# A change to a kernel

A Trainium2 kernel in raw Bass. Each change is traced through the code before it is run; then its result is given, and at the end why.

## The inputs

From the reference program:

~~~python
kernel_name = 'mk_gnn_resnorm_d4_gnn_r8_561e7b'
~~~

The reference program's inputs, by name, type and shape:

~~~text
x: float32 [12500, 16]
src: int32 [412500]
dst: int32 [412500]
edge_attr_16: float32 [412500, 16]
edge_type_8: int32 [412500]
L0_gnn_edge_emb: float32 [8, 256]
L0_gnn_w_ih: float32 [48, 16]
L0_gnn_w_hh: float32 [48, 16]
L0_gnn_b_ih: float32 [48]
L0_gnn_b_hh: float32 [48]
L1_gnn_We: float32 [16, 256]
L1_gnn_be: float32 [256]
L1_gnn_bias: float32 [16]
L2_gnn_W1: float32 [8, 16, 16]
L2_gnn_root1: float32 [16, 16]
L2_gnn_b1: float32 [16]
L2_gnn_W2: float32 [8, 16, 16]
L2_gnn_root2: float32 [16, 16]
L2_gnn_b2: float32 [16]
L3_gnn_W1: float32 [64, 32]
L3_gnn_b1: float32 [64]
L3_gnn_W2: float32 [16, 64]
L3_gnn_b2: float32 [16]
~~~

## The kernel

This version passes the check below. Parts that the changes do not touch are left out, as marked.

~~~python
from contextlib import ExitStack, contextmanager
import concourse.bass as bass
import concourse.mybir as mybir
import numpy as np
F32, I32, BF16 = mybir.dt.float32, mybir.dt.int32, mybir.dt.bfloat16
ALU = mybir.AluOpType
ACT = mybir.ActivationFunctionType
AX = mybir.AxisListType
P = 128
N_NODES = 12500
N_EDGES = 412500
D = 16
TYPES = 8
BLOCKS = -(-N_NODES // P)
# ... lines 15 to 23 left out
G = 4
# ... lines 25 to 30 left out
HID = 64
EPS = 1e-5
BOUNDED = "a block's range ends with the last tile, and a step or two of pads follow"
def memory(nc, ctx):
    m = type("Memory", (), {})()
    m.dma_sem = lambda name: ctx.enter_context(nc.semaphore(name))
    sb = lambda name, shape, dt=F32: ctx.enter_context(nc.sbuf_tensor(name, shape, dt))
    m.src_i = sb("src_i", [P, TILES], I32)
    m.dst_f = sb("dst_f", [P, TILES])
    m.type_b = sb("type_b", [P, TILES], BF16)
    m.src_lo = sb("src_lo", [P, TILES], BF16)
    m.src_hi = sb("src_hi", [P, TILES], BF16)
    m.dst_hi = sb("dst_hi", [P, TILES], BF16)
    m.x = sb("x", [P, BLOCKS, XW])
    m.r = sb("r", [P, BLOCKS, 4 * D])
    m.cnt = sb("cnt", [P, BLOCKS, TYPES])
    m.icnt = sb("icnt", [P, BLOCKS, TYPES])
# ... lines 48 to 59 stand in the diff
    m.zeros = sb("zeros", [P, 384])
    m.steps = sb("steps", [1, BLOCKS + 2], I32)
    m.last = sb("last", [1, BLOCKS], I32)
    m.tile0 = sb("tile0", [1, BLOCKS], I32)
    m.w0a = sb("w0a", [P, 4 * D])
    m.w0x = sb("w0x", [XW, 4 * D])
    m.w1a = sb("w1a", [P, D])
    m.w1b = sb("w1b", [P, D])
# ... lines 68 to 71 left out
    m.w3n = sb("w3n", [XW, 2 * HID])
    m.w3e = sb("w3e", [D, 2 * HID])
    m.w3v = sb("w3v", [2 * HID, 2 * D])
# ... lines 75 to 77 left out
def stage_semaphores(nc, prefix):
    with ExitStack() as ctx:
        used = []
        def sem(name):
            used.append(ctx.enter_context(nc.semaphore(f"{prefix}_{name}")))
            return used[-1]
        yield sem
        with nc.Block() as block:
            @block.sync
            def _(sp):
                for s in used:
                    sp.sem_clear(s)
def load_and_constants(nc, m, a, tables):
    with ExitStack() as ctx:
        sb = lambda name, shape, dt=F32: ctx.enter_context(nc.sbuf_tensor(name, shape, dt))
        pb = lambda name, shape: ctx.enter_context(nc.psum_tensor(name, shape, F32))
        sem = ctx.enter_context(stage_semaphores(nc, "load"))
# ... lines 95 to 105 left out
        ends = sb("ends", [P, 2, BLOCKS])
# ... lines 107 to 117 left out
        rows_ready, cols_in_psum, cols_taken, w0_in_psum, ends_ready, ends_in_psum, span_ready, span_in_psum = (
            sem(n) for n in ("rows_ready", "cols_in_psum", "cols_taken", "w0_in_psum", "ends_ready", "ends_in_psum",
# ... lines 120 to 122 left out
        with nc.Block() as block:
            @block.sync
            def _(sp):
# ... lines 126 to 175 left out
            def _(act):
# ... lines 177 to 179 left out
                def group(j):
# ... lines 181 to 183 left out
                    nc.scalar.copy(m.type_b[:, bass.ds(j * P, P)], ps_t[2][:, :]).then_inc(cols_taken, 1)
# ... lines 185 to 188 left out
            def _(pool):
                g = nc.gpsimd
                small = dict(allow_small_or_imprecise_dtypes=True)
                g.memset(m.ident[:, :], 0.0).then_inc(masks_zeroed, 1)
                g.memset(m.upper[:, :], 1.0).then_inc(masks_zeroed, 1)
                g.memset(m.lower[:, :], 1.0).then_inc(masks_zeroed, 1)
                pool.wait_ge(masks_zeroed, 3)
                g.affine_select(out=m.ident[:, :], in_=m.ident[:, :], compare_op=ALU.not_equal, fill=1.0, base=0,
                                pattern=[[-1, P]], channel_multiplier=1).then_inc(consts_made, 1)
                g.affine_select(out=m.upper[:, :], in_=m.upper[:, :], compare_op=ALU.is_gt, fill=0.0, base=0,
                                pattern=[[1, P]], channel_multiplier=-1).then_inc(consts_made, 1)
                g.affine_select(out=m.lower[:, :], in_=m.lower[:, :], compare_op=ALU.is_gt, fill=0.0, base=0,
                                pattern=[[-1, P]], channel_multiplier=1).then_inc(consts_made, 1)
                g.iota(m.iota[:, :], [[1, P]], base=0, channel_multiplier=0, **small)
# ... lines 203 to 208 stand in the diff
                g.iota(tnum[:, :], [[P, LOAD_GROUPS]], base=1, channel_multiplier=1, **small)
                g.iota(tback[:, :], [[-P, LOAD_GROUPS]], base=int(T_BIG), channel_multiplier=-1, **small)\
                    .then_inc(consts_made, 1)
            @block.tensor
            def _(pe):
                pe.wait_ge(consts_made, 4)
                with pe.Fori(0, LOAD_GROUPS) as j:
                    pe.wait_ge(rows_ready, j + 1)
                    pe.wait_ge(cols_taken, j)
                    for n in range(3):
                        last = nc.tensor.transpose(ps_t[n][:, :], row[n][:, :], m.ident[:, :])
# ... lines 220 to 222 left out
                pe.wait_ge(ends_ready, 1)
                nc.tensor.transpose(ps_e[0:BLOCKS, 0, :], ends[:, 0, :], m.ident[:, :])
                nc.tensor.transpose(ps_e[0:BLOCKS, 1, :], ends[:, 1, :], m.ident[:, :]).then_inc(ends_in_psum, 1)
# ... lines 226 to 231 left out
            def _(dve):
                v = nc.vector
                count = [0]
                def link(ins):
                    count[0] += 1
                    ins.then_inc(dve_step, 1)
                    dve.wait_ge(dve_step, count[0])
# ... lines 239 to 246 left out
                v.memset(m.zeros[:, :], 0.0)
                v.memset(m.x3[:, :, :], 0.0)
                v.memset(m.w0a[:, :], 0.0)
                dve.wait_ge(ids_in, 16 * 9)
                with dve.Fori(0, LOAD_GROUPS) as j:
                    dve.wait_ge(cols_in_psum, j)
                    for n in range(3):
                        last = v.tensor_copy(row[n][:, :], raw[n][:, bass.ds(j, 1), :])
                    last.then_inc(rows_ready, 1)
# ... lines 256 to 261 stand in the diff
                link(v.tensor_scalar(tmin[:, :], tmin[:, :], float(P), None, ALU.subtract))
                v.tensor_tensor(has[:, :, :], per_tile(tmin), per_block(m.first), ALU.is_lt)
                link(v.tensor_tensor(has2[:, :, :], per_tile(tmax), per_block(m.first), ALU.is_ge))
                link(v.tensor_tensor(has[:, :, :], has[:, :, :], has2[:, :, :], ALU.mult))
                link(v.tensor_tensor(has2[:, :, :], has[:, :, :], per_tile(tnum), ALU.mult))
                link(v.tensor_reduce(ends[:, 0, :], has2[:, :, :], AX.X, ALU.max))
                link(v.tensor_tensor(has2[:, :, :], has[:, :, :], per_tile(tback), ALU.mult))
                v.tensor_reduce(ends[:, 1, :], has2[:, :, :], AX.X, ALU.max).then_inc(ends_ready, 1)
# ... lines 270 to 272 left out
                link(v.tensor_reduce(span[:, 0:2], ps_e[0:BLOCKS, :, :], AX.X, ALU.max))
                link(v.tensor_scalar(span[:, 2:3], span[:, 1:2], -1.0, T_BIG, ALU.mult, ALU.add))
                link(v.tensor_scalar(span[:, 2:3], span[:, 2:3], float(REAL_TILES - 1), None, ALU.min))
                link(v.tensor_scalar(span[:, 0:1], span[:, 0:1], float(REAL_TILES), None, ALU.min))
                link(v.tensor_tensor(span[:, 3:4], span[:, 0:1], span[:, 2:3], ALU.subtract))
# ... lines 278 to 296 left out
def edge_pass(nc, m, name, table, by_attr=None, count=False, by_count=None, out_degree=False, weights=(), width=D):
# ... lines 298 to 300 left out
    with ExitStack() as ctx:
        sb = lambda n, shape, dt=F32: ctx.enter_context(nc.sbuf_tensor(f"{name}_{n}", shape, dt))
        pb = lambda n, shape: ctx.enter_context(nc.psum_tensor(f"{name}_{n}", shape, F32))
        sem = ctx.enter_context(stage_semaphores(nc, name))
# ... lines 305 to 307 left out
        sel = sb("sel", [P, G, P])
        outer = sb("outer", [P, G, cols + TYPES])
        node_row = sb("node_row", [P, P])
# ... lines 311 to 316 left out
        acc = pb("acc", [P, cols + (TYPES if count else 0)])
# ... lines 318 to 326 left out
        idx_ready, used, summed = sem("idx_ready"), sem("used"), sem("summed")
        landed = [m.dma_sem(f"{name}_landed{k}") for k in range(G)]
        attr_in = [m.dma_sem(f"{name}_attr_in{k}") for k in range(G)] if by_attr is not None else []
        row_made, block_summed, own_made, own_turned, turned_out, multiplied = (
            sem(n) for n in ("row_made", "block_summed", "own_made", "own_turned", "turned_out", "multiplied"))
        masked, ones_made, passed, sp_passed = sem("masked"), sem("ones_made"), sem("passed"), sem("sp_passed")
        def block_range(eng, b):
            i0 = eng.value_load(m.steps[0:1, bass.ds(b, 1)], min_val=0, max_val=1 << 20)
# ... lines 335 to 338 left out
        def tile(t0, i, i0, k=0, n=1, tiles=TILES):
# ... lines 340 to 343 left out
        with nc.Block() as block:
            @block.scalar
            def _(act):
# ... lines 347 to 354 left out
                def one_block(b):
                    i0, i1 = block_range(act, b)
                    t0 = first_tile(act, b)
                    with act.Fori(i0, i1) as i:
                        for k in range(G):
                            act.wait_ge(used, i * G + k + 1)
                            nc.scalar.copy(idx[:, slot(i, k)], m.src_i[:, tile(t0, i, i0, k)]).then_inc(idx_ready, 1)
# ... lines 362 to 372 left out
            def _(pool):
                n_steps = pool.value_load(m.steps[0:1, BLOCKS:BLOCKS + 1], min_val=1, max_val=1 << 20)
                with pool.Fori(0, n_steps, turn) as i:
                    for s in range(turn):
                        for k in range(G):
                            at = s * G + k
                            pool.wait_ge(landed[k], (i + s) * 16)
                            pool.sem_inc(passed, 1)
                            pool.wait_ge(idx_ready, i * G + at + 1)
                            pool.sem_inc(passed, 1)
# ... lines 383 to 386 left out
            if by_attr is not None:
                @block.sync
                def _(sp):
                    rows = by_attr.rearrange("(t p) f -> p t f", p=P)
                    with sp.Fori(0, BLOCKS) as b:
                        i0, i1 = block_range(sp, b)
                        t0 = first_tile(sp, b)
                        with sp.Fori(i0, i1) as i:
                            for k in range(G):
                                sp.wait_ge(attr_in[k], i * 16)
                                sp.sem_inc(sp_passed, 1)
                                sp.wait_ge(used, i * G + k + 1)
                                sp.sem_inc(sp_passed, 1)
# ... lines 400 to 402 left out
            def _(pe):
# ... lines 404 to 409 left out
                def one_block(b, before):
                    i0, i1 = block_range(pe, b)
                    zero = m.zeros[:, 0:acc.shape[1]]
                    nc.tensor.matmul(acc[:, :], m.zeros[:, 0:P], zero, start=True, stop=False, skip_group_check=True)
                    with pe.Fori(i0, i1) as i:
                        for k in range(G):
                            pe.wait_ge(used, i * G + k + 1 + RING)
                            if out_degree:
                                nc.tensor.matmul(hist[:, :], lo1[:, k, :], hi1[:, k, :], start=False, stop=False,
                                                 skip_group_check=True)
                            nc.tensor.matmul(acc[:, :], sel[:, k, :], outer[:, k, 0:acc.shape[1]], start=False,
                                             stop=False, skip_group_check=True).then_inc(summed, 1)
                    nc.tensor.matmul(acc[:, :], m.zeros[:, 0:P], zero, start=False, stop=True,
                                     skip_group_check=True).then_inc(block_summed, 1)
# ... lines 424 to 436 left out
                if out_degree:
                    nc.tensor.matmul(hist[:, :], zb[:, :], zb[:, 0:BLOCKS], start=False, stop=True,
                                     skip_group_check=True).then_inc(multiplied, 1)
            @block.vector
            def _(dve):
# ... lines 442 to 447 left out
                dve.sem_inc(used, RING)
                dve.sem_inc(summed, G)
                with dve.Fori(0, BLOCKS) as b:
                    i0, i1 = block_range(dve, b)
                    t0 = first_tile(dve, b)
                    v.tensor_scalar(node_row[:, :], m.iota[:, :], m.first[:, bass.ds(b, 1)], None,
                                    ALU.add).then_inc(row_made, 1)
                    with dve.Fori(i0, i1) as i:
                        dve.wait_ge(row_made, b + 1)
                        if out_degree:
                            dve.wait_ge(summed, i * G + 1)
                            v.tensor_scalar(mask[:, bass.ds((i & 1) * G, G)], m.dst_hi[:, tile(t0, i, i0, 0, G)], m.iota_blk[:, bass.ds(b, 1)],
                                            None, ALU.is_equal).then_inc(masked, 1)
                        for k in range(G):
                            dve.wait_ge(summed, i * G + k + 1)
# ... lines 463 to 475 left out
                            if attr is not None:
                                dve.wait_ge(attr_in[k], (i + 1) * 16)
                                v.tensor_tensor(out, attr[:, slot(i, k), :].squeeze(1).unsqueeze(2).to_broadcast([P, wide, D]),
                                                feats, ALU.mult).then_inc(used, 1)
                            else:
                                kinds = m.type_of_col[:, :].rearrange("p (w f) -> p w f", f=D)
                                v.scalar_tensor_tensor(out, kinds, m.type_b[:, tile(t0, i, i0, k)], feats,
                                                       ALU.is_equal, ALU.mult).then_inc(used, 1)
# ... lines 484 to 486 left out
                    dve.wait_ge(block_summed, b + 1)
                    if count:
                        v.tensor_copy(m.cnt[:, at, :].squeeze(1), acc[:, cols:cols + TYPES])
                    if by_count is not None:
                        v.tensor_tensor(own[:, 0:cols].rearrange("p (w f) -> p w f", f=D),
                                        acc[:, 0:cols].rearrange("p (w f) -> p w f", f=D),
                                        by_count[:, at, :].squeeze(1).unsqueeze(2).to_broadcast([P, TYPES, D]),
                                        ALU.mult).then_inc(own_made, 1)
                    else:
                        v.tensor_copy(own[:, 0:cols], acc[:, 0:cols]).then_inc(own_made, 1)
# ... lines 497 to 499 left out
def node_pass(nc, m, name, body, table_out=None):
    with ExitStack() as ctx:
        sb = lambda n, shape, dt=F32: ctx.enter_context(nc.sbuf_tensor(f"{name}_{n}", shape, dt))
        sem = ctx.enter_context(stage_semaphores(nc, name))
        tmp = [sb(f"tmp{n}", [P, BLOCKS, D]) for n in range(4)]
        one = [sb(f"one{n}", [P, BLOCKS]) for n in range(2)]
        step, to_act, from_act, x_ready = (sem(n) for n in ("step", "to_act", "from_act", "x_ready"))
        x_out = m.dma_sem(f"{name}_x_out")
        asked = []
        with nc.Block() as block:
            @block.vector
            def _(dve):
                v = nc.vector
                count = [0]
                def link(ins):
                    count[0] += 1
                    ins.then_inc(step, 1)
                    dve.wait_ge(step, count[0])
                def on_act(ins, func, out, in_):
                    ins.then_inc(to_act, 1)
# ... lines 520 to 533 left out
                v.tensor_tensor(out, y, per_node(one[1]), ALU.mult).then_inc(x_ready, 1)
            @block.scalar
            def _(act):
# ... lines 537 to 540 left out
            def _(sp):
# ... lines 542 to 545 left out
def relu_pass(nc, m, table_out):
    h_ready, h_out = m.dma_sem("h_ready"), m.dma_sem("h_out")
    with nc.sbuf_tensor("h_keep", [P, BLOCKS, D], F32) as keep, nc.Block() as block:
        @block.vector
        def _(dve):
# ... lines 551 to 555 left out
        def _(sp):
# ... lines 557 to 559 left out
def degree_pass(nc, m, table3, sums):
    with ExitStack() as ctx:
        sem = ctx.enter_context(stage_semaphores(nc, "degree"))
        step, to_act, from_act = (sem(n) for n in ("step", "to_act", "from_act"))
# ... lines 564 to 567 left out
        with nc.Block() as block:
            @block.vector
            def _(dve):
                v = nc.vector
                v.memset(wide_zero[:, :], 0.0).then_inc(zero_ready, 1)
                v.tensor_reduce(t[:, :], m.cnt[:, :, :], AX.X, ALU.add).then_inc(step, 1)
                dve.wait_ge(step, 1)
                v.tensor_tensor(t[:, :], t[:, :], m.deg[:, :], ALU.add).then_inc(step, 1)
                dve.wait_ge(step, 2)
                v.tensor_scalar(t[:, :], t[:, :], 1e-5, None, ALU.max).then_inc(to_act, 1)
                dve.wait_ge(from_act, 1)
                v.reciprocal(m.deg[:, :], m.deg[:, :]).then_inc(step, 1)
                dve.wait_ge(step, 3)
                v.tensor_copy(m.x3[:, :, D:D + 1].squeeze(2), m.deg[:, :])
                v.tensor_copy(m.x3[:, :, 0:D], m.x[:, :, 0:D]).then_inc(step, 1)
            @block.scalar
            def _(act):
                act.wait_ge(to_act, 1)
                nc.scalar.activation(m.deg[:, :], t[:, :], ACT.Sqrt).then_inc(from_act, 1)
            @block.sync
            def _(sp):
                sp.wait_ge(zero_ready, 1)
                for s in sums:
                    sp.dma_start(s.rearrange("(p b) f -> p (b f)", p=P), wide_zero[:, :]).then_inc(out_done, 16)
                sp.wait_ge(step, 4)
                sp.dma_start(table3.rearrange("(b p) f -> p b f", p=P), m.x3[:, :, :]).then_inc(out_done, 16)
                sp.wait_ge(out_done, 16 * (len(sums) + 1))
# ... lines 595 to 612 stand in the diff
        hid = sb("hid", [P, G, P])
        v_sb = sb("v_sb", [P, G, 2, D])
        xx = sb("xx", [P, G, 2, D])
        prods = sb("prods", [P, G, 7, D])
        dots = sb("dots", [P, G, 7])
        inv = sb("inv", [P, G, 2])
        q = sb("q", [P, G, 4])
        t2 = sb("t2", [P, G, 2])
# ... lines 621 to 645 stand in the diff
            return eng.value_load(m.steps[0:1, bass.ds(b, 1)], min_val=0, max_val=1 << 20)
        def last_step(eng, b):
            return eng.value_load(m.last[0:1, bass.ds(b, 1)], min_val=0, max_val=1 << 20)
        def first_tile(eng, b):
            return eng.value_load(m.tile0[0:1, bass.ds(b, 1)], min_val=0, max_val=REAL_TILES - 1)
        def step_tiles(t0, steps=0):
            at = nc.s_assert_within(t0 + steps * G, 0, TILES - G, skip_runtime_bounds_check_because=BOUNDED)
            return bass.ds(at, G)
        with nc.Block() as block:
            @block.sync
            def _(sp):
                with sp.Fori(0, BLOCKS) as b:
                    i0, i1 = first_step(sp, b), first_step(sp, b + 1)
                    t0 = first_tile(sp, b)
                    with sp.Fori(i0, i1) as i:
                        sp.wait_ge(idx_in, i * 16)
                        sp.wait_ge(xs_taken, i)
# ... lines 663 to 668 stand in the diff
                def gather(i, half):
                    pool.wait_ge(idx_in, (i + 1) * 16)
                    pool.sem_inc(passed, 1)
                    pool.wait_ge(xs_taken, i)
                    pool.sem_inc(passed, 1)
                    for k in range(G):
                        pool.wait_ge(landed[k], i * 16)
                        pool.sem_inc(passed, 1)
                        nc.gpsimd.indirect_dma_start(
                            out=xg[:, half, k, :], out_offset=None, in_=table,
                            in_offset=bass.IndirectOffsetOnAxis(ap=idx[:, half, k:k + 1], axis=0)).then_inc(landed[k], 16)
                def scatter(i):
                    pool.wait_ge(scatter_ready, i + 1)
                    for k in range(G):
                        pool.wait_ge(added[k], i * 16)
                        pool.sem_inc(passed, 1)
                        nc.gpsimd.indirect_dma_start(
                            out=sums[k], out_offset=bass.IndirectOffsetOnAxis(ap=out_idx[:, k:k + 1], axis=0),
                            in_=out_rows[:, k, :], in_offset=None, compute_op=ALU.add).then_inc(added[k], 16)
                gather(0, 0)
                gather(1, 1)
                with pool.Fori(0, n_less_2, 2) as i:
                    gather(i + 2, 0)
                    scatter(i)
                    gather(i + 3, 1)
                    scatter(i + 1)
                scatter(n_less_2)
                scatter(n_less_2 + 1)
                for k in range(G):
# ... lines 698 to 740 stand in the diff
                def block_nodes(b):
                    pe.wait_ge(nodes_ready, b + 1)
# ... lines 743 to 804 stand in the diff
                    late_sums(last)
                    close_block()
                last = whole_block(BLOCKS - 1)
                late_sums(last)
                close_block()
# ... lines 810 to 827 stand in the diff
                    dve.wait_ge(v_ready, i + 1)
                    v.tensor_copy(xx[:, :, 0, :], xs[:, :, 0:D])
                    v.tensor_copy(xx[:, :, 1, :], ps_v[:, :, 2 * D:3 * D])
                    v.tensor_tensor(coef[:, :], ps_v[:, :, 3 * D:3 * D + 1].squeeze(2), xs[:, :, D:D + 1].squeeze(2),
# ... lines 832 to 868 stand in the diff
                    link(v.tensor_tensor(q[:, :, 2:0:-1], t2[:, :, :], inv[:, :, ::-1], ALU.mult))
                    v.tensor_tensor(msg[:, :, :, :], v_sb[:, :, 0:1, :].to_broadcast([P, G, 2, D]),
                                    q[:, :, 0:2].unsqueeze(3).to_broadcast([P, G, 2, D]), ALU.mult)
                    link(v.tensor_tensor(part[:, :, :, :], v_sb[:, :, 1:2, :].to_broadcast([P, G, 2, D]),
# ... lines 873 to 894 stand in the diff
                with dve.Fori(0, BLOCKS - 1) as b:
                    last = whole_block(b)
                    block_nodes(b + 1)
# ... lines 898 to 908 stand in the diff
        part = [ctx.enter_context(nc.sbuf_tensor(f"part{k}", [P, BLOCKS, D], F32)) for k in range(G)]
        part_in, y_done = m.dma_sem("part_in"), m.dma_sem("y_done")
        with nc.Block() as block:
            @block.sync
            def _(sp):
                for k in range(G):
                    sp.dma_start(part[k][:, :, :], sums[k][0:NODE_PAD, :].rearrange("(b p) f -> p b f", p=P))\
                        .then_inc(part_in, 16)
                sp.wait_ge(part_in, 16 * G)
        def body(v, link, on_act, tmp, one, per_node):
            y, feats = tmp[0][:, :, :], m.x[:, :, 0:D]
            link(v.tensor_tensor(y, m.r[:, :, 0:D], feats, ALU.add))
            for k in range(G):
                link(v.tensor_tensor(y, y, part[k][:, :, :], ALU.add))
# ... lines 923 to 925 left out
        with nc.Block() as block:
            @block.sync
            def _(sp):
# ... lines 929 to 1008 left out
~~~

## The check

Each version is built for the chip and then run in the instruction-level simulator with its race detector on. The run must end, and the outputs must be finite and agree with the reference within bounds. A version can fail by a data race, a semaphore race, a deadlock, NaN or inf, wrong values, a read of memory that it has not written, or a refusal by the build. The simulator fills memory that was never written with NaN and refuses most reads of bytes that still belong to an earlier tile.

## Change 1, to the kernel above

~~~diff
--- before.py
+++ after.py
@@ -48,12 +48,14 @@
     m.deg = sb("deg", [P, BLOCKS])
     m.x3 = sb("x3", [P, BLOCKS, X3W])
     m.ident = sb("ident", [P, P])
+    m.ident_b = sb("ident_b", [P, P], BF16)
     m.upper = sb("upper", [P, P])
     m.lower = sb("lower", [P, P])
     m.iota = sb("iota", [P, P])
     m.iota_b = sb("iota_b", [P, P], BF16)
     m.iota_blk = sb("iota_blk", [P, BLOCKS])
     m.first = sb("first", [P, BLOCKS])
+    m.minus_first = sb("minus_first", [P, BLOCKS])
     m.node = sb("node", [P, BLOCKS])
     m.type_of_col = sb("type_of_col", [P, TYPES * D])
     m.spare_row = sb("spare_row", [P, 1])
@@ -203,6 +205,7 @@
                 g.iota(m.iota_b[:, :], [[1, P]], base=0, channel_multiplier=0, **small)
                 g.iota(m.iota_blk[:, :], [[1, BLOCKS]], base=0, channel_multiplier=0, **small)
                 g.iota(m.first[:, :], [[P, BLOCKS]], base=0, channel_multiplier=0, **small)
+                g.iota(m.minus_first[:, :], [[-P, BLOCKS]], base=0, channel_multiplier=0, **small)
                 g.iota(m.node[:, :], [[P, BLOCKS]], base=0, channel_multiplier=1, **small)
                 g.iota(m.type_of_col[:, :], [[1, TYPES], [0, D]], base=0, channel_multiplier=0, **small)
                 g.iota(m.spare_row[:, :], [[0, 1]], base=NODE_PAD, channel_multiplier=1, **small)
@@ -256,6 +259,7 @@
                 v.tensor_reduce(tmin[:, :], raw[1][:, :, :], AX.X, ALU.min)
                 link(v.tensor_reduce(tmax[:, :], raw[1][:, :, :], AX.X, ALU.max))
                 dve.wait_ge(consts_made, 4)
+                v.tensor_copy(m.ident_b[:, :], m.ident[:, :])
                 wide = [P, BLOCKS, LOAD_GROUPS]
                 per_tile = lambda t: t[:, :].unsqueeze(1).to_broadcast(wide)
                 per_block = lambda t: t[:, :].unsqueeze(2).to_broadcast(wide)
@@ -595,18 +599,19 @@
 def sheaf_pass(nc, m, table, sums):
     with ExitStack() as ctx:
         sb = lambda n, shape, dt=F32: ctx.enter_context(nc.sbuf_tensor(f"sheaf_{n}", shape, dt))
-        pb = lambda n, shape: ctx.enter_context(nc.psum_tensor(f"sheaf_{n}", shape, F32))
+        pb = lambda n, shape, dt=F32: ctx.enter_context(nc.psum_tensor(f"sheaf_{n}", shape, dt))
         sem = ctx.enter_context(stage_semaphores(nc, "sheaf"))
         idx = sb("idx", [P, 2, G], I32)
         xg = sb("xg", [P, 2, G, X3W])
         xs = sb("xs", [P, G, X3W])
-        dst = sb("dst", [P, G])
-        ends = sb("ends", [P, 2, G])
-        node_row = sb("node_row", [P, P])
-        sel = sb("sel", [P, G, P])
-        sel_t = sb("sel_t", [P, G, P])
-        same = sb("same", [P, G, P])
-        before = sb("before", [P, G, P])
+        dst_ring = sb("dst_ring", [P, 2, G + 1])
+        src = sb("src", [P, G])
+        dst = sb("dst", [P, G], BF16)
+        ends = sb("ends", [P, G])
+        sel = sb("sel", [P, G, P], BF16)
+        sel_t = sb("sel_t", [P, G, P], BF16)
+        same = sb("same", [P, G, P], BF16)
+        before = sb("before", [P, G, P], BF16)
         repeats = sb("repeats", [P, G])
         place = sb("place", [P, G])
         xs_t = sb("xs_t", [D, G, P])
@@ -621,25 +626,32 @@
         coef = sb("coef", [P, G])
         msg = sb("msg", [P, G, 2, D])
         part = sb("part", [P, G, 2, D])
+        msg3 = sb("msg3", [P, 3, G, 2, D], BF16)
         out_rows = sb("out_rows", [P, G, D])
         out_idx = sb("out_idx", [P, G], I32)
         nodes = sb("nodes", [P, XW])
         nodes_t = sb("nodes_t", [XW, P])
-        node_hid = sb("node_hid", [P, 2 * HID])
-        rows_d, rows_s, ps_xs, ps_h = (pb(n, [P, G, P]) for n in ("rows_d", "rows_s", "ps_xs", "ps_h"))
-        ps_v = pb("ps_v", [P, G, 64])
-        ps_sum = pb("ps_sum", [P, G, D])
-        ps_b = pb("ps_b", [P, 2, P])
-        acc = pb("acc", [P, D])
-        (xs_taken, dst_ready, ends_ready, rows_d_ready, rows_s_ready, sel_t_ready, xs_turned, xs_t_ready, hid_in_psum,
-         hid_ready, v_ready, v_taken, msg_ready, summed, scatter_ready, row_made, block_summed, nodes_ready,
+        hid_rest = sb("hid_rest", [P, 2 * HID])
+        node_hid3 = sb("node_hid3", [P, 3, 2 * HID], BF16)
+        x3_rest = sb("x3_rest", [P, BLOCKS, D + 1])
+        x3_3 = sb("x3_3", [P, BLOCKS, 3, D + 1], BF16)
+        rows_s, ps_xs, ps_h = (pb(n, [P, G, P]) for n in ("rows_s", "ps_xs", "ps_h"))
+        rows_d = pb("rows_d", [P, 2, G, P], BF16)[:, 0, :, :]
+        ps_sel = pb("ps_sel", [P, 2, G, P], BF16)[:, 0, :, :]
+        ps_v = pb("ps_v", [P, 2, G, 64])[:, 0, :, :]
+        shared = pb("shared", [P, 512])
+        ps_sum = shared[:, 0:G * D].rearrange("p (k d) -> p k d", d=D)
+        ps_b = shared[:, 2 * P:].rearrange("p (n e) -> p n e", e=P)
+        acc = pb("acc", [P, 512])[:, 0:3 * D].rearrange("p (n d) -> p n d", d=D)
+        (act_passed, src_ready, same_made, x3_split, hid_split, sel_turned, sel_ready, xs_taken, dst_ready, ends_ready, rows_d_ready, rows_s_ready, sel_t_ready, xs_turned, xs_t_ready, hid_in_psum,
+         hid_ready, v_ready, v_taken, msg_ready, summed, scatter_ready, block_summed, nodes_ready,
          nodes_turned, nodes_t_ready, node_hid_in_psum, node_hid_ready, sums_taken, step, passed, sp_passed) = (
             sem(n) for n in (
-                "xs_taken", "dst_ready", "ends_ready", "rows_d_ready", "rows_s_ready", "sel_t_ready", "xs_turned",
+                "act_passed", "src_ready", "same_made", "x3_split", "hid_split", "sel_turned", "sel_ready", "xs_taken", "dst_ready", "ends_ready", "rows_d_ready", "rows_s_ready", "sel_t_ready", "xs_turned",
                 "xs_t_ready", "hid_in_psum", "hid_ready", "v_ready", "v_taken", "msg_ready", "summed", "scatter_ready",
-                "row_made", "block_summed", "nodes_ready", "nodes_turned", "nodes_t_ready", "node_hid_in_psum",
+                "block_summed", "nodes_ready", "nodes_turned", "nodes_t_ready", "node_hid_in_psum",
                 "node_hid_ready", "sums_taken", "step", "passed", "sp_passed"))
-        idx_in = m.dma_sem("idx_in")
+        idx_in, dst_in, first_in = (m.dma_sem(n) for n in ("idx_in", "dst_in", "first_in"))
         landed = [m.dma_sem(f"sheaf_landed{k}") for k in range(G)]
         added = [m.dma_sem(f"added{k}") for k in range(G)]
         def first_step(eng, b):
@@ -663,6 +675,23 @@
                         sp.sem_inc(sp_passed, 1)
                         sp.dma_start(idx[:, bass.ds(i & 1, 1), :].squeeze(1),
                                      m.src_i[:, step_tiles(t0, i - i0)]).then_inc(idx_in, 16)
+                        sp.wait_ge(dst_in, i * 16)
+                        sp.sem_inc(sp_passed, 1)
+                        sp.dma_start(dst_ring[:, bass.ds(i & 1, 1), 0:G].squeeze(1),
+                                     m.dst_f[:, step_tiles(t0, i - i0)]).then_inc(dst_in, 16)
+                        sp.wait_ge(first_in, i * 16)
+                        sp.sem_inc(sp_passed, 1)
+                        sp.dma_start(dst_ring[:, bass.ds(i & 1, 1), G:G + 1].squeeze(1),
+                                     m.minus_first[:, bass.ds(b, 1)]).then_inc(first_in, 16)
+                n = sp.value_load(m.steps[0:1, BLOCKS:BLOCKS + 1], min_val=2, max_val=1 << 20)
+                sp.wait_ge(dst_in, n * 16)
+                sp.wait_ge(first_in, n * 16)
+                sp.wait_ge(xs_taken, n)
+                sp.dma_start(dst_ring[:, 0, 0:G], m.dst_f[:, 0:G]).then_inc(dst_in, 16)
+                sp.dma_start(dst_ring[:, 0, G:G + 1], m.minus_first[:, 0:1]).then_inc(first_in, 16)
+                sp.wait_ge(dst_in, (n + 1) * 16)
+                sp.wait_ge(first_in, (n + 1) * 16)
+                sp.sem_inc(sp_passed, 1)
             @block.gpsimd
             def _(pool):
                 n_less_2 = pool.value_load(m.steps[0:1, BLOCKS + 1:BLOCKS + 2], min_val=2, max_val=1 << 20)
@@ -698,43 +727,69 @@
                     pool.wait_ge(added[k], (n_less_2 + 2) * 16)
             @block.scalar
             def _(act):
-                def early(i, tiles):
+                def take_src(i, tiles):
+                    act.wait_ge(rows_s_ready, i)
+                    act.sem_inc(act_passed, 1)
+                    nc.scalar.copy(src[:, :], m.src_i[:, tiles]).then_inc(src_ready, 1)
+                def take_dst(i):
+                    act.wait_ge(dst_in, (i + 1) * 16)
+                    act.wait_ge(first_in, (i + 1) * 16)
                     act.wait_ge(rows_d_ready, i)
-                    nc.scalar.copy(dst[:, :], m.dst_f[:, tiles]).then_inc(dst_ready, 1)
+                    nc.scalar.activation(dst[:, :], dst_ring[:, bass.ds(i & 1, 1), 0:G].squeeze(1), ACT.Identity,
+                                         bias=dst_ring[:, bass.ds(i & 1, 1), G:G + 1].squeeze(1)).then_inc(dst_ready, 1)
+                def take_xs(i):
                     act.wait_ge(v_taken, i)
                     for k in range(G):
                         act.wait_ge(landed[k], (i + 1) * 16)
                     nc.scalar.copy(xs[:, :, :], xg[:, bass.ds(i & 1, 1), :, :].squeeze(1)).then_inc(xs_taken, 1)
+                def early(i, tiles):
+                    take_dst(i + 1)
                     act.wait_ge(xs_turned, i + 1)
                     nc.scalar.copy(xs_t[:, :, :], ps_xs[0:D, :, :]).then_inc(xs_t_ready, 1)
+                    take_src(i, tiles)
                     act.wait_ge(hid_in_psum, i + 1)
                     nc.scalar.activation(hid[:, :, :], ps_h[:, :, :], ACT.Relu).then_inc(hid_ready, 1)
-                def late_ends(i, tiles):
                     act.wait_ge(msg_ready, i)
-                    nc.scalar.copy(ends[:, 0, :], m.src_i[:, tiles])
-                    nc.scalar.copy(ends[:, 1, :], m.dst_f[:, tiles]).then_inc(ends_ready, 1)
+                    act.sem_inc(act_passed, 1)
+                    nc.scalar.copy(ends[:, :], m.src_i[:, tiles]).then_inc(ends_ready, 1)
                 def late_rows(i):
                     act.wait_ge(summed, 2 * i + 1)
                     for k in range(G):
                         act.wait_ge(added[k], i * 16)
                     nc.scalar.copy(out_idx[:, :], place[:, :])
                     nc.scalar.copy(out_rows[:, :, :], ps_sum[:, :, :]).then_inc(scatter_ready, 1)
-                def whole_block(b):
+                def take_sel(i):
+                    act.wait_ge(sel_turned, i + 1)
+                    nc.scalar.copy(sel[:, :, :], ps_sel).then_inc(sel_ready, 1)
+                def next_sel(i):
+                    act.wait_ge(summed, 2 * i + 2)
+                    take_sel(i + 1)
+                def whole_block(b, end=None):
                     i0, last, t0 = first_step(act, b), last_step(act, b), first_tile(act, b)
-                    with act.Fori(i0, last) as i:
-                        late_ends(i, step_tiles(t0, i - i0))
+                    with act.Fori(i0, end if end is not None else last) as i:
                         early(i + 1, step_tiles(t0, i + 1 - i0))
                         late_rows(i)
-                    late_ends(last, step_tiles(t0, last - i0))
-                    return last
+                        take_xs(i + 2)
+                        next_sel(i)
+                    return i0, last, t0
+                n_less_2 = act.value_load(m.steps[0:1, BLOCKS + 1:BLOCKS + 2], min_val=2, max_val=1 << 20)
                 act.sem_inc(xs_taken, 1)
+                take_dst(0)
+                take_xs(0)
                 early(0, step_tiles(first_tile(act, 0)))
+                take_sel(0)
+                take_xs(1)
                 with act.Fori(0, BLOCKS - 1) as b:
-                    last = whole_block(b)
+                    _, last, _ = whole_block(b)
                     early(last + 1, step_tiles(first_tile(act, b + 1)))
                     late_rows(last)
-                last = whole_block(BLOCKS - 1)
-                late_rows(last)
+                    take_xs(last + 2)
+                    next_sel(last)
+                i0, last, t0 = whole_block(BLOCKS - 1, n_less_2)
+                early(n_less_2 + 1, step_tiles(t0, n_less_2 + 1 - i0))
+                late_rows(n_less_2)
+                next_sel(n_less_2)
+                late_rows(n_less_2 + 1)
             @block.tensor
             def _(pe):
                 mm, tr = nc.tensor.matmul, nc.tensor.transpose
@@ -743,62 +798,76 @@
                     tr(ps_b[0:XW, 0, :], nodes[:, :], m.ident[:, :]).then_inc(nodes_turned, 1)
                     pe.wait_ge(nodes_t_ready, b + 1)
                     mm(ps_b[:, 1, :], nodes_t[:, :], m.w3n[:, :], start=True, stop=True).then_inc(node_hid_in_psum, 1)
+                def turn_dst(i):
+                    pe.wait_ge(dst_ready, i + 1)
+                    pe.wait_ge(sel_t_ready, i)
+                    for k in range(G):
+                        last = tr(rows_d[:, k, :], dst[:, k:k + 1].to_broadcast([P, P]), m.ident_b[:, :])
+                    last.then_inc(rows_d_ready, 1)
+                def turn_src(i):
+                    pe.wait_ge(src_ready, i + 1)
+                    pe.wait_ge(same_made, i)
+                    for k in range(G):
+                        last = tr(rows_s[:, k, :], src[:, k:k + 1].to_broadcast([P, P]), m.ident[:, :])
+                    last.then_inc(rows_s_ready, 1)
                 def early(i, b):
-                    pe.wait_ge(dst_ready, i + 1)
-                    for k in range(G):
-                        last = tr(rows_d[:, k, :], dst[:, k:k + 1].to_broadcast([P, P]), m.ident[:, :])
-                    last.then_inc(rows_d_ready, 1)
+                    pe.wait_ge(sel_t_ready, i + 1)
+                    for n in range(3):
+                        mm(ps_h[:, :, :], node_hid3[:, n, :], sel_t[:, :, :], start=n == 0, stop=False)
+                    pe.wait_ge(v_taken, i)
+                    for k in range(G):
+                        for n in range(3):
+                            mm(ps_v[:, k, 2 * D:3 * D + 1], sel_t[:, k, :], x3_3[:, bass.ds(b, 1), n, :].squeeze(1),
+                               start=n == 0, stop=n == 2)
                     pe.wait_ge(xs_taken, i + 2)
                     for k in range(G):
                         last = tr(ps_xs[0:D, k, :], xs[:, k, 0:D], m.ident[:, :])
                     last.then_inc(xs_turned, 1)
-                    pe.wait_ge(sel_t_ready, i + 1)
-                    mm(ps_h[:, :, :], node_hid[:, :], sel_t[:, :, :], start=True, stop=False)
+                    turn_dst(i + 1)
                     pe.wait_ge(xs_t_ready, i + 1)
                     mm(ps_h[:, :, :], m.w3e[:, :], xs_t[:, :, :], start=False, stop=True).then_inc(hid_in_psum, 1)
-                    pe.wait_ge(v_taken, i)
-                    for k in range(G):
-                        mm(ps_v[:, k, 2 * D:3 * D + 1], sel_t[:, k, :], m.x3[:, bass.ds(b, 1), 0:D + 1].squeeze(1),
-                           start=True, stop=True)
+                    pe.wait_ge(sel_ready, i)
+                    for k in range(G):
+                        last = tr(ps_sel[:, k, :], sel_t[:, k, :], m.ident_b[:, :])
+                    last.then_inc(sel_turned, 1)
                     pe.wait_ge(hid_ready, i + 1)
                     for k in range(G):
                         last = mm(ps_v[:, k, 0:2 * D], hid[:, k, :], m.w3v[:, :], start=True, stop=True)
                     last.then_inc(v_ready, 1)
-                def late_rows(i):
-                    pe.wait_ge(ends_ready, i + 1)
-                    for k in range(G):
-                        last = tr(rows_s[:, k, :], ends[:, 0, k:k + 1].to_broadcast([P, P]), m.ident[:, :])
-                    last.then_inc(rows_s_ready, 1)
+                    turn_src(i)
                 def late_sums(i):
                     pe.wait_ge(scatter_ready, i)
                     pe.wait_ge(msg_ready, i + 1)
                     for k in range(G):
-                        last = mm(ps_sum[:, k, :], same[:, k, :], msg[:, k, 1, :], start=True, stop=True)
+                        for n in range(3):
+                            last = mm(ps_sum[:, k, :], same[:, k, :], msg3[:, n, k, 1, :], start=n == 0, stop=n == 2)
                     last.then_inc(summed, 1)
-                    for k in range(G):
-                        last = mm(acc[:, :], sel[:, k, :], msg[:, k, 0, :], start=False, stop=False,
+                    pe.wait_ge(sel_ready, i + 1)
+                    for k in range(G):
+                        last = mm(acc[:, :, :], sel[:, k, :], msg3[:, :, k, 0, :], start=False, stop=False,
                                   skip_group_check=True)
                     last.then_inc(summed, 1)
                 def open_block(b):
                     pe.wait_ge(sums_taken, b)
-                    mm(acc[:, :], m.zeros[:, 0:P], m.zeros[:, 0:D], start=True, stop=False, skip_group_check=True)
+                    mm(acc[:, :, :], m.zeros[:, 0:P], m.zeros[:, 0:3 * D], start=True, stop=False, skip_group_check=True)
                 def close_block():
-                    mm(acc[:, :], m.zeros[:, 0:P], m.zeros[:, 0:D], start=False, stop=True,
+                    mm(acc[:, :, :], m.zeros[:, 0:P], m.zeros[:, 0:3 * D], start=False, stop=True,
                        skip_group_check=True).then_inc(block_summed, 1)
                 def whole_block(b):
                     i0, last = first_step(pe, b), last_step(pe, b)
                     open_block(b)
                     with pe.Fori(i0, last) as i:
-                        late_rows(i)
                         early(i + 1, b)
                         late_sums(i)
-                    late_rows(last)
                     return last
                 block_nodes(0)
                 pe.wait_ge(node_hid_ready, 1)
+                pe.wait_ge(x3_split, 3)
+                turn_dst(0)
                 early(0, 0)
                 with pe.Fori(0, BLOCKS - 1) as b:
                     last = whole_block(b)
+                    pe.wait_ge(scatter_ready, last)
                     block_nodes(b + 1)
                     pe.wait_ge(node_hid_ready, b + 2)
                     early(last + 1, b + 1)
@@ -810,18 +879,25 @@
             @block.vector
             def _(dve):
                 v = nc.vector
-                LINKS = 14
+                LINKS = 16
                 def block_nodes(b):
                     v.tensor_copy(nodes[:, :], m.x[:, bass.ds(b, 1), :].squeeze(1)).then_inc(nodes_ready, 1)
                     dve.wait_ge(nodes_turned, b + 1)
                     v.tensor_copy(nodes_t[:, :], ps_b[0:XW, 0, :]).then_inc(nodes_t_ready, 1)
                 def block_hidden(b):
                     dve.wait_ge(node_hid_in_psum, b + 1)
-                    v.tensor_copy(node_hid[:, :], ps_b[:, 1, :]).then_inc(node_hid_ready, 1)
+                    v.tensor_copy(node_hid3[:, 0, :], ps_b[:, 1, :]).then_inc(hid_split, 1)
+                    dve.wait_ge(hid_split, 2 * b + 1)
+                    v.tensor_tensor(hid_rest[:, :], ps_b[:, 1, :], node_hid3[:, 0, :], ALU.subtract)
+                    v.tensor_tensor(node_hid3[:, 1, :], ps_b[:, 1, :], node_hid3[:, 0, :], ALU.subtract)\
+                        .then_inc(hid_split, 1)
+                    dve.wait_ge(hid_split, 2 * b + 2)
+                    v.tensor_tensor(node_hid3[:, 2, :], hid_rest[:, :], node_hid3[:, 1, :], ALU.subtract)\
+                        .then_inc(node_hid_ready, 1)
                 def early(i, b):
                     dve.wait_ge(v_ready, i)
                     dve.wait_ge(rows_d_ready, i + 1)
-                    v.tensor_scalar(sel_t[:, :, :], rows_d[:, :, :], m.node[:, bass.ds(b, 1)], None, ALU.is_equal)\
+                    v.tensor_scalar(sel_t[:, :, :], rows_d, m.node[:, 0:1], None, ALU.is_equal)\
                         .then_inc(sel_t_ready, 1)
                 def take_v(i):
                     dve.wait_ge(msg_ready, i)
@@ -832,37 +908,48 @@
                                     ALU.mult)
                     v.tensor_tensor(v_sb[:, :, :, :].rearrange("p k n d -> p k (n d)"), ps_v[:, :, 0:2 * D],
                                     m.bias3[:, :].unsqueeze(1).to_broadcast([P, G, 2 * D]), ALU.add).then_inc(v_taken, 1)
-                def late(i, b):
+                def late(i):
                     done = [0]
-                    def link(ins):
+                    def made(ins):
                         done[0] += 1
                         ins.then_inc(step, 1)
-                        dve.wait_ge(step, i * LINKS + done[0])
+                        return done[0]
+                    def need(number):
+                        dve.wait_ge(step, i * LINKS + number)
+                    def link(ins):
+                        need(made(ins))
                     dve.wait_ge(summed, 2 * i)
-                    dve.wait_ge(row_made, b + 1)
+                    dve.wait_ge(ends_ready, i + 1)
                     dve.wait_ge(rows_s_ready, i + 1)
-                    for k in range(G):
-                        last = v.tensor_scalar(same[:, k, :], rows_s[:, k, :], ends[:, 0, k:k + 1], None, ALU.is_equal)
-                    link(last)
-                    for k in range(G):
-                        v.tensor_scalar(sel[:, k, :], node_row[:, :], ends[:, 1, k:k + 1], None, ALU.is_equal)
-                    for k in range(G):
-                        last = v.tensor_tensor_reduce(before[:, k, :], same[:, k, :], m.lower[:, :], 1.0, 0.0,
-                                                      ALU.mult, ALU.add, accum_out=repeats[:, k:k + 1])
-                    dve.wait_ge(scatter_ready, i)
-                    link(v.tensor_scalar(place[:, :], ends[:, 0, :], -1.0, m.spare_row[:, 0:1], ALU.mult, ALU.add))
-                    link(v.scalar_tensor_tensor(place[:, :], repeats[:, :], 0.0, place[:, :], ALU.is_gt, ALU.mult))
-                    v.tensor_tensor(place[:, :], ends[:, 0, :], place[:, :], ALU.add)
+                    v.tensor_tensor(same[:, :, :], rows_s[:, :, :], ends[:, :].unsqueeze(2).to_broadcast([P, G, P]),
+                                    ALU.is_equal).then_inc(same_made, 1)
                     dve.wait_ge(v_taken, i + 1)
                     v.tensor_tensor(prods[:, :, 0:2, :], v_sb[:, :, :, :], v_sb[:, :, :, :], ALU.mult)
                     v.tensor_tensor(prods[:, :, 2, :], v_sb[:, :, 0, :], v_sb[:, :, 1, :], ALU.mult)
                     for n in range(2):
                         last = v.tensor_tensor(prods[:, :, 3 + 2 * n:5 + 2 * n, :], v_sb[:, :, :, :],
                                                xx[:, :, n:n + 1, :].to_broadcast([P, G, 2, D]), ALU.mult)
-                    link(last)
-                    link(v.tensor_reduce(dots[:, :, :], prods[:, :, :, :], AX.X, ALU.add))
-                    link(v.tensor_scalar(inv[:, :, :], dots[:, :, 0:2], 0.5, 0.5e-24, ALU.mult, ALU.max))
-                    link(v.reciprocal(inv[:, :, :], inv[:, :, :]))
+                    prods_made = made(last)
+                    dve.wait_ge(same_made, i + 1)
+                    for k in range(G):
+                        last = v.tensor_tensor_reduce(before[:, k, :], same[:, k, :], m.lower[:, :], 1.0, 0.0,
+                                                      ALU.mult, ALU.add, accum_out=repeats[:, k:k + 1])
+                    made(last)
+                    need(prods_made)
+                    dots_made = made(v.tensor_reduce(dots[:, :, :], prods[:, :, :, :], AX.X, ALU.add))
+                    dve.wait_ge(scatter_ready, i)
+                    place_made = made(v.tensor_scalar(place[:, :], ends[:, :], -1.0, m.spare_row[:, 0:1],
+                                                      ALU.mult, ALU.add))
+                    need(dots_made)
+                    inv_made = made(v.tensor_scalar(inv[:, :, :], dots[:, :, 0:2], 0.5, 0.5e-24, ALU.mult, ALU.max))
+                    need(place_made)
+                    place_made = made(v.scalar_tensor_tensor(place[:, :], repeats[:, :], 0.0, place[:, :],
+                                                             ALU.is_gt, ALU.mult))
+                    need(inv_made)
+                    inv_made = made(v.reciprocal(inv[:, :, :], inv[:, :, :]))
+                    need(place_made)
+                    v.tensor_tensor(place[:, :], ends[:, :], place[:, :], ALU.add)
+                    need(inv_made)
                     link(v.tensor_tensor(q[:, :, 0:4:3], dots[:, :, 3:7:3], inv[:, :, :], ALU.mult))
                     link(v.tensor_tensor(t2[:, :, :], q[:, :, 0:4:3], dots[:, :, 2:3].to_broadcast([P, G, 2]), ALU.mult))
                     link(v.tensor_tensor(t2[:, :, :], dots[:, :, 4:6], t2[:, :, :], ALU.subtract))
@@ -873,22 +960,34 @@
                                          q[:, :, 2:4].unsqueeze(3).to_broadcast([P, G, 2, D]), ALU.mult))
                     link(v.tensor_tensor(msg[:, :, :, :], msg[:, :, :, :], part[:, :, :, :], ALU.add))
                     link(v.tensor_tensor(part[:, :, :, :], xx[:, :, :, :], msg[:, :, :, :], ALU.subtract))
+                    flat = lambda t: t.rearrange("p k n d -> p k (n d)")
+                    by_coef = coef[:, :].unsqueeze(2).to_broadcast([P, G, 2 * D])
+                    v.tensor_tensor(flat(msg3[:, 0, :, :, :]), flat(part[:, :, :, :]), by_coef, ALU.mult)
+                    link(v.tensor_tensor(flat(msg[:, :, :, :]), flat(part[:, :, :, :]), by_coef, ALU.mult))
+                    v.tensor_tensor(msg3[:, 1, :, :, :], msg[:, :, :, :], msg3[:, 0, :, :, :], ALU.subtract)
+                    link(v.tensor_tensor(part[:, :, :, :], msg[:, :, :, :], msg3[:, 0, :, :, :], ALU.subtract))
                     assert done[0] == LINKS, done
-                    v.tensor_tensor(msg[:, :, :, :].rearrange("p k n d -> p k (n d)"),
-                                    part[:, :, :, :].rearrange("p k n d -> p k (n d)"),
-                                    coef[:, :].unsqueeze(2).to_broadcast([P, G, 2 * D]), ALU.mult).then_inc(msg_ready, 1)
+                    v.tensor_tensor(msg3[:, 2, :, :, :], part[:, :, :, :], msg3[:, 1, :, :, :], ALU.subtract)\
+                        .then_inc(msg_ready, 1)
                 def whole_block(b):
                     i0, last = first_step(dve, b), last_step(dve, b)
-                    v.tensor_scalar(node_row[:, :], m.iota[:, :], m.first[:, bass.ds(b, 1)], None, ALU.add)\
-                        .then_inc(row_made, 1)
                     with dve.Fori(i0, last) as i:
                         take_v(i)
                         early(i + 1, b)
-                        late(i, b)
+                        late(i)
                     return last
                 def take_sums(b):
                     dve.wait_ge(block_summed, b + 1)
-                    v.tensor_copy(m.r[:, bass.ds(b, 1), 0:D].squeeze(1), acc[:, :]).then_inc(sums_taken, 1)
+                    v.tensor_reduce(m.r[:, bass.ds(b, 1), 0:D].squeeze(1), acc[:, :, :].rearrange("p n d -> p d n"),
+                                    AX.X, ALU.add).then_inc(sums_taken, 1)
+                v.tensor_copy(x3_3[:, :, 0, :], m.x3[:, :, 0:D + 1]).then_inc(x3_split, 1)
+                dve.wait_ge(x3_split, 1)
+                v.tensor_tensor(x3_rest[:, :, :], m.x3[:, :, 0:D + 1], x3_3[:, :, 0, :], ALU.subtract)
+                v.tensor_tensor(x3_3[:, :, 1, :], m.x3[:, :, 0:D + 1], x3_3[:, :, 0, :], ALU.subtract)\
+                    .then_inc(x3_split, 1)
+                dve.wait_ge(x3_split, 2)
+                v.tensor_tensor(x3_3[:, :, 2, :], x3_rest[:, :, :], x3_3[:, :, 1, :], ALU.subtract)\
+                    .then_inc(x3_split, 1)
                 block_nodes(0)
                 block_hidden(0)
                 early(0, 0)
@@ -898,11 +997,11 @@
                     take_v(last)
                     block_hidden(b + 1)
                     early(last + 1, b + 1)
-                    late(last, b)
+                    late(last)
                     take_sums(b)
                 last = whole_block(BLOCKS - 1)
                 take_v(last)
-                late(last, BLOCKS - 1)
+                late(last)
                 take_sums(BLOCKS - 1)
 def last_nodes(nc, m, sums, out):
     with ExitStack() as ctx:
~~~

### Trace

1. The hunks, in order.
- `memory`: adds `ident_b` [128,128] BF16 and `minus_first` [128,BLOCKS].
- Pool constants: an iota fills `minus_first` with -128·b.
- DVE load: copies `ident` into `ident_b` after `consts_made` 4.
- Sheaf buffers: `pb` takes a dtype. New `dst_ring`, `src`, `msg3`, `node_hid3`, `hid_rest`, `x3_rest`, `x3_3`; `dst`, `sel`, `sel_t`, `same`, `before` become BF16. PSUM gains `ps_sel`; `rows_d` becomes BF16; `ps_sum` and `ps_b` share `shared`; `acc` is 3·D wide. New semaphores, `row_made` removed.
- SP: DMAs into `dst_ring` each step, plus one tail pair.
- ACT: `take_src`, `take_dst`, `take_xs`, `take_sel`, `next_sel`; `late_ends` folds into `early`.
- PE: `turn_dst`, `turn_src`, three-part BF16 matmuls, transposes into `ps_sel`.
- DVE: BF16 splits, LINKS 16, `sel` no longer made here, `take_sums` reduces.

2. PSUM. `rows_s`, `ps_xs`, `ps_h`: 4·128·4 = 2048 B each. `rows_d`, `ps_sel`: 2·4·128·2 = 2048 B. `ps_v`: 2·4·64·4 = 2048 B. `shared`, `acc`: 2048 B. That is eight banks, 16 KiB, exactly the limit. SBUF grows by 98·17·4 + 98·3·17·2 ≈ 16.7 KB; the total cannot be formed, since TILES and XW are left out.

3. Operands. The BF16 transposes write BF16 PSUM, which the Trainium skill, "PSUM — Partial Sum Buffer", allows for transposes; runs are 128 long and word-aligned. Every new matmul pairs BF16 with BF16: `node_hid3`×`sel_t`, `sel_t`×`x3_3`, `same`×`msg3`, `sel`×`msg3`. Each new DVE op takes at most one PSUM tensor. `ident_b` and `minus_first` are written in the load block. Whether the builder objects to `tensor_tensor_reduce` with BF16 `before` is not shown; its `accum_out` `repeats` stays F32.

4. LINKS. `made`: prods, before, dots, place, inv, place, inv = 7. Links: three printed, q, part, msg add, part subtract = 7; two new. The sum is 16, matching. The old count, 1+2+4+7 = 14, agrees with the old constant.

5. Can SP stall on `dst_ring`? SP step j waits `xs_taken >= j`. `xs_taken` is 1 at the start and i+2 after `take_xs(i)`. ACT runs `take_dst(0)` (SP step 0), `take_xs(0)` (value 2), then `early(0)` with `take_dst(1)` (SP step 1, needs 1). In trip i, `take_dst(i+2)` needs SP step i+2, and `take_xs(i+1)` has already given i+3. At the end `early(n-1)` calls `take_dst(n)`, needing `dst_in >= (n+1)·16`; the tail DMA supplies it. No cycle here.

6. Is the slot overwritten while read? SP step j overwrites the slot that `take_dst(j-2)` reads. The wait `xs_taken >= j` is met by the copy in `take_xs(j-2)`, which ACT executes after `take_dst(j-2)`: for j=2, `take_dst(0)` precedes `take_xs(0)`; for j=3, `take_dst(1)` in `early(0)` precedes `take_xs(1)`. The PSUM page states the ScalarE queue is strict FIFO and that an engine-attached increment fires on completion. The tail writes slot 0. Pool steps by two up to `n_less_2`, which takes n to be even; then `n & 1` = 0, and `xs_taken >= n` covers `take_dst(n-2)`. The ring is ordered.

7. `shared`: two engines in one bank? PE `late_sums(i)` writes `ps_sum` after `scatter_ready >= i`. ACT `late_rows(i)` reads it after `summed >= 2i+1`. At a block boundary PE waits `scatter_ready >= last`, so `late_rows(last-1)` has finished before `block_nodes(b+1)` writes `ps_b`. DVE reads of `ps_b` end at the second `hid_split` increment, followed by `node_hid_ready`; PE waits `node_hid_ready >= b+2` before `early(last+1)` and `late_sums(last)`. `late_rows(last)` therefore follows every `ps_b` access of that boundary. Each `start=True` group in the bank runs whole and alone, so cleared bits cost nothing.

8. `ps_v`. PE writes columns 32:49 after `v_taken >= i`, group by group for k, start at n=0; a later start clears bits only, and finished data stays. `take_v(i)` reads after `v_ready >= i+1`. `ps_h` opens at n=0 and closes with `w3e`; ACT's Relu(i-1) precedes it, as PE waited `hid_ready >= i` in `early(i-1)`.

9. `rows_d`, `dst`, `sel_t`. `turn_dst(i)` waits `sel_t_ready >= i`, the DVE read of the previous `rows_d`. `take_dst(i)` waits `rows_d_ready >= i` before rewriting `dst`. DVE `early(i)` rewrites `sel_t` after `v_ready >= i`, which follows the `ps_sel` transposes of step i-1; matmuls complete in order. `turn_dst(n)` runs in `early(n-1)`, with `dst_ready` n+1 and `sel_t_ready` n both reached.

10. `sel`, `ps_sel`. PE `early(i+1)` waits `sel_ready >= i+1`, from `take_sel(i)`. `take_sel(0)` needs `sel_turned` 1 from `early(0)`. `next_sel(0)` waits `summed >= 2`, so `late_sums(0)` has finished with `sel`, then takes `sel_turned` 2. `early(2)` needs 2, given in ACT trip 0, with no dependence on PE trip 1. `late_sums(n-1)` needs n, from `next_sel(n_less_2)`. Both directions are closed.

11. `xs`. `take_xs(i+2)` waits `v_taken >= i+2`, from `take_v(i+1)`, needing `msg_ready >= i+1` and `v_ready >= i+2`; `late(i)` needs `ends_ready >= i+1` and `scatter_ready >= i`, both earlier on ACT. PE's transposes of `xs(i+1)` precede `v_ready`. The last call is `take_xs(n-1)`, with gathers 0..n-1 issued. The last ACT block loops to `n_less_2`; a one-step last block would misalign this, but the lines forming `steps` and `last` (278–296) are left out.

12. `src`, `rows_s`, `ends`, `same`. `take_src(i)` waits `rows_s_ready >= i`. `turn_src(i)` waits `same_made >= i`; in PE `early(i+1)` that is `late(i)`'s first op, needing `summed >= 2i`, `rows_s_ready >= i+1`, `ends_ready >= i+1`, all earlier. `ends(i+1)` is written after `msg_ready >= i+1`, past every read in `late(i)`; `msg_ready` does not depend on `late_sums(i)`. `same` and `msg3` are rewritten after `summed >= 2i`. `place` is rewritten after `scatter_ready >= i`.

13. Same-engine reads. `repeats` (link 2) is covered by `need(dots_made)` = 3, in FIFO order. `msg3[:,0]` precedes a link, `msg3[:,1]` too. `hid_rest` and `x3_rest` precede an incrementing op that is waited on. `coef`, `xx` precede `v_taken`. `before` was written in `late(i-1)`, long linked.

14. Values. `dst` = dst − 128·b in BF16: 0..127 exact. A value ≥128 rounds to ≥128 and a negative stays negative, so `is_equal` with `m.node[:, 0:1]` (partition index) matches the old test. The bias slot belongs to step j's own block. `sel` is the transpose of `sel_t`. Three BF16 parts rebuild about 24 bits, and `take_sums` adds the three `acc` planes. The pad step in slot 0 feeds only an unread `rows_d`.

15. No printed line leads to a fault: banks total eight, counts agree, each ring closes. The riskiest new access is the shared `ps_sum`/`ps_b` bank, closed by `pe.wait_ge(scatter_ready, last)` and `node_hid_ready`. Residual risk lies in the builder's dtype checks and the unseen step table. The forecast is a pass.

Verdict before the run: it passes the check (chance of passing: 62 in 100).

### Result

The version passed the check.

## Why change 1 passed

A near version failed with a data race:

~~~text
PsumBankConflict: PSUM bank conflict (core 0): PE WRITE(sheaf_turned_b) and the earlier Activation READ(sheaf_turned_b) both use PSUM bank 3, partitions 0-31, and nothing orders them: the earlier instruction is Activation instruction #15476 and engine PE is only synchronized with Activation instructions through #15474.
Prior Instruction I-4510 : ACT TensorCopy wait:S[sheaf_sel_turned]>=1 out=[dt.bfloat16@sheaf_sel_set:[[512, 128], [1, 512]]] in=[dt.bfloat16@sheaf_turned_b_set+512:[[1024, 128], [1, 512]]]  update:S[sheaf_sel_ready]++1
[cut]
~~~

From that version to this one (the hunks that bear on the fault; 4 others are left out):

~~~diff
--- before.py
+++ after.py
@@ -637,10 +637,11 @@
         x3_3 = sb("x3_3", [P, BLOCKS, 3, D + 1], BF16)
         rows_s, ps_xs, ps_h = (pb(n, [P, G, P]) for n in ("rows_s", "ps_xs", "ps_h"))
-        turned_b = pb("turned_b", [P, 2, G, P], BF16)
-        rows_d, ps_sel = turned_b[:, 0, :, :], turned_b[:, 1, :, :]
-        ps_v = pb("ps_v", [P, G, 64])
-        ps_sum = pb("ps_sum", [P, G, D])
-        ps_b = pb("ps_b", [P, 2, P])
-        acc = pb("acc", [P, 3, D])
+        rows_d = pb("rows_d", [P, 2, G, P], BF16)[:, 0, :, :]
+        ps_sel = pb("ps_sel", [P, 2, G, P], BF16)[:, 0, :, :]
+        ps_v = pb("ps_v", [P, 2, G, 64])[:, 0, :, :]
+        shared = pb("shared", [P, 512])
+        ps_sum = shared[:, 0:G * D].rearrange("p (k d) -> p k d", d=D)
+        ps_b = shared[:, 2 * P:].rearrange("p (n e) -> p n e", e=P)
+        acc = pb("acc", [P, 512])[:, 0:3 * D].rearrange("p (n d) -> p n d", d=D)
         (act_passed, src_ready, same_made, x3_split, hid_split, sel_turned, sel_ready, xs_taken, dst_ready, ends_ready, rows_d_ready, rows_s_ready, sel_t_ready, xs_turned, xs_t_ready, hid_in_psum,
          hid_ready, v_ready, v_taken, msg_ready, summed, scatter_ready, block_summed, nodes_ready,
@@ -829,4 +820,15 @@
                             mm(ps_v[:, k, 2 * D:3 * D + 1], sel_t[:, k, :], x3_3[:, bass.ds(b, 1), n, :].squeeze(1),
                                start=n == 0, stop=n == 2)
+                    pe.wait_ge(xs_taken, i + 2)
+                    for k in range(G):
+                        last = tr(ps_xs[0:D, k, :], xs[:, k, 0:D], m.ident[:, :])
+                    last.then_inc(xs_turned, 1)
+                    turn_dst(i + 1)
+                    pe.wait_ge(xs_t_ready, i + 1)
+                    mm(ps_h[:, :, :], m.w3e[:, :], xs_t[:, :, :], start=False, stop=True).then_inc(hid_in_psum, 1)
+                    pe.wait_ge(sel_ready, i)
+                    for k in range(G):
+                        last = tr(ps_sel[:, k, :], sel_t[:, k, :], m.ident_b[:, :])
+                    last.then_inc(sel_turned, 1)
                     pe.wait_ge(hid_ready, i + 1)
                     for k in range(G):
@@ -834,5 +836,4 @@
                     last.then_inc(v_ready, 1)
                     turn_src(i)
-                    turn_dst(i + 1)
                 def late_sums(i):
                     pe.wait_ge(scatter_ready, i)
@@ -867,4 +868,5 @@
                 with pe.Fori(0, BLOCKS - 1) as b:
                     last = whole_block(b)
+                    pe.wait_ge(scatter_ready, last)
                     block_nodes(b + 1)
                     pe.wait_ge(node_hid_ready, b + 2)
~~~

The deciding rule is in the Trainium skill, "PSUM — Partial Sum Buffer": two engines on one bank × quadrant collide even at disjoint columns. The message applies the same rule.

In the near version `turned_b`, 2·4·128·2 = 2048 B, held `rows_d` and `ps_sel` in bank 3. The message names the ScalarE copy from `sheaf_turned_b_set+512` under `sel_turned>=1`, which is `take_sel(0)`. The PE instruction is cut from the message. It is likely `turn_dst(1)`, which then closed `early(0)` and waits only on `dst_ready` and `sel_t_ready`. In the passing version the `ps_sel` transposes wait on `sel_ready`, which orders them; their place in the near version is not printed.

The passing version keeps these accesses but gives each tile a whole bank: `rows_d = pb("rows_d", [P, 2, G, P], BF16)[:, 0, :, :]`, and likewise `ps_sel`. Moving `turn_dst(i + 1)` ahead of the `ps_sel` transposes orders that PE–ScalarE pair. It would still leave VectorE's read of `rows_d` in `early(i + 1)` unordered against `take_sel(i)` (not run), so the split is what holds.

With eight banks in use, `ps_sum` and `ps_b` share `shared`. There `pe.wait_ge(scatter_ready, last)` holds the `ps_b` writes behind ScalarE's `ps_sum` read. `pe.wait_ge(node_hid_ready, b + 2)` holds the next `ps_sum` write behind VectorE's `ps_b` reads. Removing either wait was not run, and the simulator pass settles nothing about the chip.

The trace in hindsight. Steps 2 and 7 decided it: eight full-bank tiles, and the waits that close `shared`. No step asked why `rows_d` and `ps_sel` are padded to a bank each, so step 15 missed the risk the near version hit.

Step 2's "SBUF grows by … ≈ 16.7 KB" is false. It counts only `x3_rest` and `x3_3` (16,660 B). All additions come to 19,412 B and removals or shrinkage to 5,144 B, a net 14,268 B per partition.

Step 6's even n was inferred from the Pool loop, and step 11 rested on the left-out lines forming `steps` and `last`. The pass settles both for these inputs, and settles step 3's doubt: the build accepts BF16 `before`.

To carry over. When a raw Bass change adds or repacks PSUM tiles, map each tile to its bank. For every bank holding two tiles, find what orders each pair of different engines touching the same quadrant of it, reads against reads included; disjoint columns do not separate them.
